# A change to a kernel

A Trainium2 kernel in Tile for eight cores. Each change is traced through the code before it is run; then its result is given, and at the end why.

## The inputs

From the reference program:

~~~python
kernel_name = 'mk_xattn_ffn_d1_seqx_r2_272f84'
~~~

The reference program's inputs, by name, type and shape, before any split over the cores:

~~~text
x: bfloat16 [2, 1024, 2048]
ctx_4096: bfloat16 [2, 2048, 2048]
L0_xattn_x1_scale: bfloat16 [1]
L0_xattn_x1_zp: bfloat16 [1]
L0_xattn_x2_scale: bfloat16 [1]
L0_xattn_x2_zp: bfloat16 [1]
L0_ffn_W_base: bfloat16 [2048, 2048]
L0_ffn_b_base: bfloat16 [2048]
L0_ffn_W_router: bfloat16 [8, 2048]
L0_ffn_lora_A: bfloat16 [8, 16, 2048]
L0_ffn_lora_B: bfloat16 [8, 2048, 16]
~~~

## The kernel

This version passes the check below.

~~~python
from contextlib import ExitStack
import concourse.bass as bass
import concourse.tile as tile
from concourse import mybir
from concourse.masks import make_identity
from concourse.libnrt import PhysicalAddress, get_dma_mask_from_physical, logical_to_physical_core_id
BF = mybir.dt.bfloat16
FP16 = mybir.dt.float16
F32 = mybir.dt.float32
U32 = mybir.dt.uint32
OP = mybir.AluOpType
AF = mybir.ActivationFunctionType
ET = mybir.EngineType
def input_shard_spec():
    return {
        "x": ("core_a", ("core_b", "hbm"), None),
        "ctx_4096": ("core_a", None, None),
        "L0_ffn_lora_A": (None, None, ("core_a", "core_b", "hbm")),
        "L0_ffn_W_router": (None, ("core_a", "core_b", "hbm")),
    }
def kernel(tc, ins, outs):
    nc = tc.nc
    x = ins["x"][:].flatten_outer_dims()
    ctx = ins["ctx_4096"][:].flatten_outer_dims()
    W = ins["L0_ffn_W_base"][:]
    bvec = ins["L0_ffn_b_base"][:]
    Wr = ins["L0_ffn_W_router"][:]
    lA = ins["L0_ffn_lora_A"][:].rearrange("e r d -> (e r) d")
    lB = ins["L0_ffn_lora_B"][:]
    out = outs[0][:].flatten_outer_dims()
    outv = out.rearrange("(r t p) d -> t p r d", r=8, t=2)
    NK = 16
    groups = [list(range(8))]
    def after(a, b):
        tc.add_manual_dep(
            a.ins,
            b.ins.name,
            mybir.DependencyInfo(mybir.DependencyClass.Sync, mybir.DependencyReason.DATA),
            reason="order",
        )
    with (
        tc.sbuf_pool(name="big", bufs=1) as big,
        tc.sbuf_pool(name="sm", bufs=1) as sm,
        tc.psum_pool(name="ps", bufs=8) as psp,
        tc.manual_schedule(engines={ET.PE, ET.DVE, ET.Activation, ET.Pool, ET.SP}),
    ):
        xs = [sm.tile([128, 2048], BF, name=f"xs{t}") for t in range(2)]
        qs = sm.tile([128, 4], BF, name="qs")
        qn = ("L0_xattn_x1_scale", "L0_xattn_x2_scale", "L0_xattn_x1_zp", "L0_xattn_x2_zp")
        for c in range(4):
            (nc.scalar if c % 2 else nc.sync).dma_start(
                out=xs[0][:, 512 * c : 512 * c + 512], in_=x[0:128, 512 * c : 512 * c + 512]
            )
        def load_q(i, eng):
            eng.dma_start(out=qs[:, i : i + 1], in_=ins[qn[i]][:].partition_broadcast(128))
        load_q(0, nc.gpsimd)
        load_q(1, nc.gpsimd)
        load_q(2, nc.scalar)
        ctxs = [big.tile([128, 2, 2048], BF, name=f"ctx{p}") for p in range(8)]
        ctx_loads = []
        def load_ctx(k):
            ctx_loads.append(nc.sync.dma_start(out=ctxs[k // 2][:, k % 2, :], in_=ctx[128 * k : 128 * k + 128, :]))
        load_ctx(0)
        load_q(3, nc.sync)
        nc.sync.dma_start(out=xs[1][:], in_=x[128:256, :])
        pid = nc.sync.partition_id()
        Wn = big.tile([128, 2, 2048], BF, name="Wn")
        def load_w(ob):
            n = 32 if ob else 64
            for i in range(128 // n):
                nc.sync.dma_start(
                    out=Wn[n * i : n * i + n, ob, :], in_=W[bass.ds(pid * n + 1024 * ob + 8 * n * i, n), :]
                )
        lBn = sm.tile([128, 2, 8, 16], BF, name="lBn")
        lAn = sm.tile([128, 256], BF, name="lAn")
        Wrn = sm.tile([8, 256], BF, name="Wrn")
        load_ctx(1)
        load_w(0)
        load_w(1)
        load_ctx(2)
        load_ctx(3)
        lb = [(0, 0), (0, 1), (1, 0), (1, 1), (1, 2), (1, 3)]
        for k in range(4, 10):
            load_ctx(k)
            ob, i = lb[k - 4]
            n = 32 if ob else 64
            nc.sync.dma_start(
                out=lBn[n * i : n * i + n, ob],
                in_=lB[:, bass.ds(pid * n + 1024 * ob + 8 * n * i, n), :].rearrange("e o r -> o e r"),
            )
        nc.sync.dma_start(out=lAn[:], in_=lA)
        nc.sync.dma_start(out=Wrn[:], in_=Wr)
        for k in range(10, NK):
            load_ctx(k)
        bias = sm.tile([128, 2048], BF, name="bias")
        bias_loads = []
        def load_bias(c0, c1):
            bias_loads.append(nc.sync.dma_start(out=bias[:, c0:c1], in_=bvec[c0:c1].partition_broadcast(128)))
        load_bias(512, 2048)
        identb = sm.tile([128, 128], BF, name="identb")
        ident16 = sm.tile([128, 128], FP16, name="ident16")
        iota8 = sm.tile([128, 8], F32, name="iota8")
        mhalf = sm.tile([128, 1], F32, name="mhalf")
        sh = sm.tile([128, 4], F32, name="sh")
        st1 = sm.tile([128, 21], F32, name="st1b")
        warm = sm.tile([128, 1], F32, name="warm")
        nc.gpsimd.memset(mhalf[:], -0.5)
        nc.scalar.activation(warm[:], mhalf[:], AF.Identity, bias=mhalf[:], scale=1.0)
        make_identity(nc, ident16[:])
        nc.gpsimd.tensor_copy(identb[:], ident16[:])
        nc.gpsimd.memset(st1[:, 18:19], 512.0)
        for e in range(8):
            nc.gpsimd.memset(iota8[:, e : e + 1], float(e))
        sc = sm.tile([128, 4], F32, name="sc")
        inv = sm.tile([128, 2], F32, name="inv")
        zo = sm.tile([128, 2], F32, name="zo")
        nzo = sm.tile([128, 2], F32, name="nzo")
        s12 = sm.tile([128, 1], F32, name="s12")
        nsz = sm.tile([128, 1], F32, name="nsz")
        ssq = sm.tile([128, 1], F32, name="ssq")
        def scalars():
            nc.vector.tensor_copy(sc[:, 0:2], qs[:, 0:2])
            nc.vector.tensor_scalar(zo[:, 0:1], qs[:, 2:3], 1024.0, None, OP.add)
            nc.vector.reciprocal(inv[:], sc[:, 0:2])
            nc.vector.tensor_scalar(zo[:, 1:2], qs[:, 3:4], 1024.0, None, OP.add)
            nc.vector.tensor_scalar(nzo[:], zo[:], -1.0, None, OP.mult)
            nc.vector.tensor_tensor(s12[:], sc[:, 0:1], sc[:, 1:2], OP.mult)
            nc.vector.tensor_tensor(nsz[:], s12[:], nzo[:, 1:2], OP.mult)
        xqT = [sm.tile([128, NK, 128], FP16, name=f"xqT{t}") for t in range(2)]
        x1 = [sm.tile([128, 2048], F32, name=f"x1_{t}") for t in range(2)]
        xq = [sm.tile([128, 2048], FP16, name=f"xq{t}") for t in range(2)]
        st = [sm.tile([128, 4, 6], F32, name=f"st{t}") for t in range(4)]
        mv = [sm.tile([128, 2], F32, name=f"mv{t}") for t in range(4)]
        ve = [sm.tile([128, 1], F32, name=f"ve{t}") for t in range(4)]
        rs = [sm.tile([128, 1], F32, name=f"rs{t}") for t in range(4)]
        nm = [sm.tile([128, 1], F32, name=f"nm{t}") for t in range(4)]
        B = [sm.tile([128, 1], F32, name=f"B{t}") for t in range(2)]
        def x_bn(t, c):
            dst = st1[:, 6 * c : 6 * c + 6] if t else st[0][:, c, :]
            nc.vector.bn_stats(dst, xs[t][:, 512 * c : 512 * c + 512])
        def x1_part_act():
            src = xs[1][:, 1536:2048]
            junk = x1[1][:, 0:512]
            nc.scalar.activation(sh[:, 0:1], src[:, 0:1], AF.Identity, scale=-1.0)
            nc.scalar.activation(junk, src, AF.Identity, bias=sh[:, 0:1], scale=1.0, accum_out=sh[:, 1:2])
            nc.scalar.activation(junk, src, AF.Square, bias=sh[:, 0:1], scale=1.0, accum_out=sh[:, 2:3])
        def x1_part_stats():
            nc.vector.scalar_tensor_tensor(sh[:, 3:4], sh[:, 1:2], 1.0 / 512, sh[:, 1:2], OP.mult, OP.mult)
            nc.vector.scalar_tensor_tensor(st1[:, 19:20], sh[:, 1:2], 1.0 / 512, sh[:, 0:1], OP.mult, OP.subtract)
            nc.vector.tensor_tensor(st1[:, 20:21], sh[:, 2:3], sh[:, 3:4], OP.subtract)
        def rstd(i):
            nc.vector.bn_aggr(mv[i][:], st1[:] if i == 1 else st[i][:])
            if i < 2:
                nc.vector.tensor_scalar(ve[i][:], mv[i][:, 1:2], 1e-5, ssq[:], OP.add, OP.mult)
            else:
                nc.vector.tensor_scalar(ve[i][:], mv[i][:, 1:2], 1e-5, None, OP.add)
            nc.gpsimd.tensor_tensor(rs[i][:], ve[i][:], mhalf[:], OP.pow)
        def x_b(t):
            nc.vector.scalar_tensor_tensor(B[t][:], mv[t][:, 0:1], rs[t][:], zo[:, 0:1], OP.mult, OP.subtract)
        def x_q(t, k0, n):
            sl = slice(128 * k0, 128 * (k0 + n))
            nc.vector.tensor_scalar(xq[t][:, sl], xs[t][:, sl], rs[t][:], B[t][:], OP.mult, OP.subtract)
            nc.vector.tensor_scalar(xq[t][:, sl], xq[t][:, sl], 1024.0, 1279.0, OP.max, OP.min)
        def tr(src, k0, n):
            pt = psp.tile([128, n, 128], FP16, name="ps", tag="ps")
            for k in range(n):
                nc.tensor.transpose(pt[:, k, :], src[:, 128 * (k0 + k) : 128 * (k0 + k) + 128], ident16[:])
            return pt
        def x_ev(t, k0, n, pt, eng="a"):
            pt = pt[:, :, :]
            if eng == "v":
                nc.vector.tensor_scalar(xqT[t][:, k0 : k0 + n, :], pt, nzo[:, 0:1], None, OP.add)
                return
            nc.scalar.activation(xqT[t][:, k0 : k0 + n, :], pt, AF.Identity, bias=nzo[:, 0:1], scale=1.0)
        def x_tr(t, k0, n, eng="a"):
            x_ev(t, k0, n, tr(xq[t], k0, n), eng)
        rsum = [sm.tile([128, 1], F32, name=f"rsum{t}") for t in range(2)]
        corr = [sm.tile([128, 1], F32, name=f"corr{t}") for t in range(2)]
        def xc_rowsum(t):
            nc.scalar.activation(
                x1[t][:].bitcast(FP16)[:, 0:2048], xq[t][:], AF.Identity, bias=nzo[:, 0:1], scale=1.0, accum_out=rsum[t][:]
            )
        def xc_add(t):
            nc.vector.tensor_tensor(corr[t][:], rsum[t][:], nsz[:], OP.mult)
            if t:
                nc.scalar.activation(x1[t][:], xs[t][:], AF.Identity, bias=corr[t][:], scale=1.0)
            else:
                nc.vector.tensor_scalar(x1[t][:], xs[t][:], corr[t][:], None, OP.add)
        WTm = big.tile([128, 4, 17, 64], BF, name="WTm")
        ATm = sm.tile([128, 2, 136], BF, name="ATm")
        WTa = [big.tile([128, 8, 17 * 64], BF, name=f"WTa{j}") for j in range(4)]
        ATa = sm.tile([128, 8, 2 * 136], BF, name="ATa")
        def w_tr(ob, gs=(0, 1)):
            pts = []
            for g in gs:
                pt = psp.tile([128, 8, 2, 64], BF, name="ps", tag="ps")
                for kk in range(8):
                    k = 8 * g + kk
                    nc.tensor.transpose(
                        pt[:, kk].rearrange("p j i -> p (j i)"), Wn[:, ob, 128 * k : 128 * k + 128], identb[:]
                    )
                pts.append(pt)
            return pts
        def w_ev(ob, g, pt):
            nc.scalar.copy(
                WTm[:, 2 * ob : 2 * ob + 2, 8 * g : 8 * g + 8, :].rearrange("p j k i -> p k j i"), pt[:]
            )
        def prep_lora():
            pt = psp.tile([128, 1024], BF, name="ps", tag="ps")
            for ob in range(2):
                nc.tensor.transpose(
                    pt[:, 128 * ob : 128 * ob + 128], lBn[:, ob].rearrange("p e r -> p (e r)"), identb[:]
                )
            for kk in range(2):
                nc.tensor.transpose(pt[:, 256 + 128 * kk : 384 + 128 * kk], lAn[:, 128 * kk : 128 * kk + 128], identb[:])
                nc.tensor.transpose(
                    pt[:, 512 + 8 * kk : 520 + 8 * kk], Wrn[:, 128 * kk : 128 * kk + 128], identb[0:8, 0:8]
                )
            nc.scalar.copy(WTm[:, :, 16, :], pt[:, 0:256].rearrange("p (j i) -> p j i", j=4))
            nc.scalar.copy(ATm[:, :, 0:128], pt[:, 256:512].rearrange("p (k e) -> p k e", k=2))
            nc.scalar.copy(ATm[:, :, 128:136], pt[:, 512:528].rearrange("p (k e) -> p k e", k=2))
        def cq(k):
            src = ctxs[k // 2][:, k % 2, :]
            return src, src.bitcast(FP16)
        def cq1(k, eng):
            src, q = cq(k)
            for e, sl in eng:
                if e == "a":
                    nc.scalar.activation(q[:, sl], src[:, sl], AF.Identity, bias=zo[:, 1:2], scale=inv[:, 1:2])
                elif e == "p":
                    nc.gpsimd.tensor_scalar(q[:, sl], src[:, sl], inv[:, 1:2], zo[:, 1:2], OP.mult, OP.add)
                else:
                    nc.vector.tensor_scalar(q[:, sl], src[:, sl], inv[:, 1:2], zo[:, 1:2], OP.mult, OP.add)
        lo, hi, al = slice(0, 1024), slice(1024, 2048), slice(0, 2048)
        def cq2(k, sl=al):
            _, q = cq(k)
            nc.vector.tensor_scalar(q[:, sl], q[:, sl], 1024.0, 1279.0, OP.max, OP.min)
        pat = [[], []]
        def mm(t, k, c):
            nc.tensor.matmul(
                pat[t][c][:],
                xqT[t][:, k, :],
                cq(k)[1][:, 512 * c : 512 * c + 512],
                start=(k == 0),
                stop=(k == NK - 1),
            )
        def attn(t, k):
            for c in range(4 - t):
                if k == 0:
                    pat[t].append(psp.tile([128, 512], F32, name="ps", tag="ps"))
                mm(t, k, c)
        pw = psp.tile([128, 512], F32, name="ps", tag="ps")
        def warm_pe(n):
            for i in range(n):
                nc.tensor.matmul(pw[:], xs[0][:, 1024:1152], xs[0][:, 1024:1536], start=True, stop=True)
        warm_pe(8)
        x_bn(0, 0)
        x_bn(0, 1)
        x_bn(0, 2)
        x_bn(0, 3)
        nc.vector.tensor_tensor(ssq[:], qs[:, 0:1], qs[:, 0:1], OP.mult)
        rstd(0)
        scalars()
        cq1(0, [("a", lo), ("p", hi)])
        x_b(0)
        x_q(0, 0, 4)
        p0 = tr(xq[0], 0, 1)
        p1 = tr(xq[0], 1, 3)
        cq2(0, lo)
        x_ev(0, 0, 1, p0, "v")
        x1_part_act()
        x_ev(0, 1, 3, p1)
        cq2(0, hi)
        attn(0, 0)
        x_bn(1, 0)
        x_bn(1, 1)
        x1_part_stats()
        x_bn(1, 2)
        cq1(1, [("a", lo), ("p", hi)])
        w0 = w_tr(0)
        w_ev(0, 0, w0[0])
        w_ev(0, 1, w0[1])
        rstd(1)
        cq2(1, lo)
        cq2(1, hi)
        attn(0, 1)
        x_b(1)
        x_q(1, 0, 4)
        w10 = w_tr(1, [0])
        p0 = tr(xq[1], 0, 1)
        x_ev(1, 0, 1, p0, "v")
        p1 = tr(xq[1], 1, 3)
        x_ev(1, 1, 3, p1, "v")
        w11 = w_tr(1, [1])
        cq1(2, [("v", lo), ("p", hi)])
        cq2(2, lo)
        cq2(2, hi)
        cq1(3, [("v", al)])
        cq2(3)
        x_q(0, 4, 4)
        w_ev(1, 0, w10[0])
        w_ev(1, 1, w11[0])
        attn(1, 0)
        attn(1, 1)
        def quant(g, second=(("a", al),), one=(("p", al),)):
            cq1(g, one)
            if g == 4:
                x_ev(1, 4, 4, both[:, 4:8, :])
            cq1(g + 1, second)
            cq2(g)
            if g == 4:
                x_ev(0, 4, 4, both[:, 0:4, :], "v")
                x_q(0, 8, 8)
            cq1(g + 2, [("v", al)])
            cq2(g + 1)
            cq2(g + 2)
        attn(0, 2)
        attn(1, 2)
        x_q(1, 4, 4)
        attn(0, 3)
        both = psp.tile([128, 8, 128], FP16, name="ps", tag="ps")
        for t in range(2):
            for k in range(4):
                nc.tensor.transpose(both[:, 4 * t + k, :], xq[t][:, 512 + 128 * k : 640 + 128 * k], ident16[:])
        attn(1, 3)
        quant(4, [("p", hi), ("a", lo)], [("p", lo), ("a", hi)])
        stack = ExitStack()
        cc = stack.enter_context(
            tc.collective(replica_groups=groups, shared_outs=[ATa[:], *[w[:] for w in WTa]], sems=5)
        )
        attn(0, 4)
        attn(1, 4)
        x_tr(0, 8, 8)
        x_q(1, 8, 8)
        quant(7)
        attn(0, 5)
        attn(0, 6)
        x_tr(1, 8, 8)
        attn(1, 5)
        xc_rowsum(0)
        quant(10)
        xc_rowsum(1)
        xc_add(0)
        def bdiff(j, a, b):
            n = 64 if j < 2 else 32
            u, v = WTm[:, j, 8 * a : 8 * a + 8, 0:n], WTm[:, j, 8 * b : 8 * b + 8, 0:n]
            nc.gpsimd.tensor_tensor(u, u, v, OP.subtract)
        bdiff(1, 0, 1)
        k1 = 6
        for k in range(7, 13):
            while k1 < 0.75 * k + 0.1:
                attn(1, k1)
                k1 += 1
            attn(0, k)
            if k == 9:
                prep_lora()
                quant(13)
                xc_add(1)
        if True:
            for i, (dst, src) in enumerate(
                [(WTa[1][:], WTm[:, 1].rearrange("p k i -> p (k i)"))]
                + [(ATa[:], ATm[:].rearrange("p a b -> p (a b)"))]
                + [(WTa[j][:], WTm[:, j].rearrange("p k i -> p (k i)")) for j in (2, 3, 0)]
            ):
                if i >= 2:
                    bdiff(*((2, 1, 0), (3, 0, 1), (0, 1, 0))[i - 2])
                inc = cc.remote_dma_broadcast_einops(dst, src, remote_sem=cc.sems[i], repeat="R p f -> S p R f")
                if i == 0:
                    after(cc.last_trigger, ctx_loads[11])
                if i == 4:
                    load_bias(0, 512)
                    for b in bias_loads[1:]:
                        after(b, cc.last_trigger)
                cc.wait_inc(cc.sems[i], inc, acquire=[dst])
            stack.close()
        xfT = [sm.tile([128, NK, 128], FP16, name=f"xfT{t}", tag=f"xqT{t}") for t in range(2)]
        xf = [sm.tile([128, 2048], FP16, name=f"xf{t}", tag=f"xs{t}") for t in range(2)]
        hwT = [sm.tile([128, 128], BF, name=f"hwT{t}") for t in range(2)]
        def ln2_ev(t, c):
            sl = slice(512 * c, 512 * c + 512)
            nc.vector.scalar_tensor_tensor(x1[t][:, sl], pat[t][c][:], s12[:], x1[t][:, sl], OP.mult, OP.add)
            nc.vector.bn_stats(st[2 + t][:, c, :], x1[t][:, sl])
        def ln2_xf(t):
            rstd(2 + t)
            nc.vector.scalar_tensor_tensor(nm[2 + t][:], mv[2 + t][:, 0:1], -1.0, rs[2 + t][:], OP.mult, OP.mult)
            nc.vector.tensor_scalar(xf[t][:, 0:1024], x1[t][:, 0:1024], rs[2 + t][:], nm[2 + t][:], OP.mult, OP.add)
            nc.scalar.activation(
                xf[t][:, 1024:2048], x1[t][:, 1024:2048], AF.Identity, bias=nm[2 + t][:], scale=rs[2 + t][:]
            )
        def ln2_tr(t, h):
            pt = tr(xf[t], 8 * h, 8)
            if h == 0:
                nc.vector.tensor_copy(xfT[t][:, 0:8, :], pt[:])
            else:
                nc.scalar.copy(xfT[t][:, 8:16, :], pt[:])
        def addbias(t, j=None):
            sl = slice(0, 2048) if j is None else slice(512 * j, 512 * j + 512)
            nc.gpsimd.tensor_tensor(x1[t][:, sl], x1[t][:, sl], bias[:, sl], OP.add)
        ph = [None, None]
        def lora_h(t, ks):
            if 0 in ks:
                ph[t] = psp.tile([128, 136], F32, name="ps", tag="ps")
            for k in ks:
                nc.tensor.matmul(
                    ph[t][:],
                    xfT[t][:, k, :],
                    ATa[:, k // 2, 136 * (k % 2) : 136 * (k % 2) + 136],
                    start=(k == 0),
                    stop=(k == NK - 1),
                )
        def small(n, t, shape, dt=F32):
            return sm.tile(shape, dt, name=f"{n}_{t}")
        hw = [sm.tile([128, 8, 16], BF, name=f"hw{t}") for t in range(2)]
        def router(t, mid=None):
            lg = small("lg", t, [128, 8])
            nc.vector.tensor_copy(lg[:], ph[t][:, 128:136])
            mx = small("mx", t, [128, 8])
            nc.vector.max(mx[:], lg[:])
            ix = small("ix", t, [128, 8], U32)
            d = small("d", t, [128, 1])
            nc.vector.tensor_tensor(d[:], mx[:, 1:2], mx[:, 0:1], OP.subtract)
            e = small("e", t, [128, 1])
            nc.scalar.activation(e[:], d[:], AF.Exp)
            nc.vector.max_index(ix[:], mx[:], lg[:])
            ixf = small("ixf", t, [128, 2])
            nc.vector.tensor_copy(ixf[:], ix[:, 0:2])
            den = small("den", t, [128, 1])
            nc.vector.tensor_scalar(den[:], e[:], 1.0, 0.5, OP.add, OP.mult)
            p0 = small("p0", t, [128, 1])
            nc.vector.reciprocal(p0[:], den[:])
            p1 = small("p1", t, [128, 1])
            nc.vector.tensor_tensor(p1[:], p0[:], e[:], OP.mult)
            if mid:
                mid()
            w0 = small("w0", t, [128, 8])
            nc.vector.tensor_scalar(w0[:], iota8[:], ixf[:, 0:1], p0[:], OP.is_equal, OP.mult)
            w1 = small("w1", t, [128, 8])
            nc.vector.tensor_scalar(w1[:], iota8[:], ixf[:, 1:2], p1[:], OP.is_equal, OP.mult)
            w = small("ws", t, [128, 8])
            nc.vector.tensor_tensor(w[:], w0[:], w1[:], OP.add)
            nc.vector.tensor_tensor(
                hw[t][:],
                ph[t][:, 0:128].rearrange("p (e r) -> p e r", e=8),
                w[:].unsqueeze(2).to_broadcast([128, 8, 16]),
                OP.mult,
            )
        def hw_t(t):
            pt = psp.tile([128, 128], BF, name="ps", tag="ps")
            nc.tensor.transpose(pt[:], hw[t][:].rearrange("p e r -> p (e r)"), identb[:])
            nc.scalar.copy(hwT[t][:], pt[:])
        osb = [sm.tile([128, 2048], BF, name=f"osb{t}", tag=f"xq{t}") for t in range(2)]
        comb = [sm.tile([128, 8, 128], FP16, name="comb0")[:]]
        lo8, hi8 = slice(0, 8), slice(8, 16)
        def acomb(eng, i, a, b, op):
            eng.tensor_tensor(comb[i], xfT[a[0]][:, a[1], :], xfT[b[0]][:, b[1], :], op)
        def wcols(j, k0, n, u=None):
            v = WTa[j][:, :, 64 * k0 : 64 * (k0 + n)]
            if u is None:
                return v
            return v.rearrange("p r (k i) -> p r k i", i=64)[:, :, :, 32 * u : 32 * u + 32]
        def bcomb(eng, dst, a, u=None, k0=0, n=8):
            n = 1 if dst[1] == 2 else n
            o = wcols(dst[0], 8 * dst[1] + k0, n, u)
            eng.tensor_tensor(o, o, wcols(a[0], 8 * a[1] + k0, n, u), OP.add)
        def bank(u=None):
            return psp.tile([128, 512 if u is None else 256], F32, name="ps", tag="ps")
        def wk(j, k, u):
            c = 64 * k if u is None else 64 * k + 32 * u
            return WTa[j][:, :, c : c + (64 if u is None else 32)]
        def prod(ps, lhs, k0, j, h, u=None, ks=range(8), start=True, stop=False):
            for k in ks:
                nc.tensor.matmul(
                    ps[:], lhs[:, k0 + k, :], wk(j, 8 * h + k, u), start=start and k == 0, stop=stop and k == 7
                )
        def lora(ps, t, j, u=None):
            nc.tensor.matmul(ps[:], hwT[t][:], wk(j, 16, u), start=False, stop=True)
        def cols(j, u=None, h=None):
            c, w = (512 * j, 512) if u is None else (512 * j + 256 * u, 256)
            return slice(c, c + w) if h is None else slice(c + 256 * h, c + 256 * h + 256)
        def upd(t, j, src, op, u=None):
            v = x1[t][:, cols(j, u)]
            nc.vector.tensor_tensor(v, v, src[:], op)
        def padd(t, j, src, u=None):
            v = x1[t][:, cols(j, u)]
            nc.gpsimd.tensor_tensor(v, v, src, OP.add)
        def outp(ps, t, j, u=None, h=None):
            sl = cols(j, u, h)
            src = ps[:] if h is None else ps[:, 256 * h : 256 * h + 256]
            nc.vector.tensor_tensor(osb[t][:, sl], src, x1[t][:, sl], OP.add)
        order = [(0, 1280, 256), (0, 512, 512), (0, 1536, 512), (1, 1024, 256)]
        order += [(1, 0, 256), (1, 256, 256), (0, 0, 256), (0, 256, 256), (1, 512, 256), (1, 768, 256)]
        order += [(1, 1280, 256), (0, 1024, 256), (1, 1536, 256), (1, 1792, 256)]
        flat = [c[:].rearrange("p a b -> p (a b)") for c in ctxs]
        recv = []
        n512, room = 0, 4096 * sum(w == 512 for _, _, w in order)
        for t, o, w in order:
            at = room if w == 256 else 4096 * n512
            recv.append(flat[at // 4096][:, at % 4096 : at % 4096 + 8 * w].rearrange("p (r f) -> p r f", r=8))
            if w == 256:
                room += 2048
            else:
                n512 += 1
        def send(cc, i):
            t, o, w = order[i]
            mine = osb[t][:, o : o + w]
            total = 3 * 16 + 4 * 8
            for arm in tc.SwitchCoreId([ET.Pool, ET.SP], n=256):
                rank = arm.logical % 8
                if rank:
                    dst = logical_to_physical_core_id(arm.logical - rank, arm.node_id_4)
                    mask = get_dma_mask_from_physical(arm.pa.phys, dst)
                    pd = PhysicalAddress.from_phys(dst, node_id=arm.node_id_4)
                    cc.remote_dma(
                        recv[i][:, rank, :],
                        mine,
                        remote_sem=cc.sems[i],
                        pid=pd.pnc,
                        routing_id=pd.rid,
                        dma_engine_mask=mask,
                    )
                else:
                    if i == 0:
                        cc.wait_entry_barrier(synchronizes=[recv[0]])
                    own = {0: (1, 0), 1: ()}.get(i, (i,))
                    for t_, o_, w_ in [order[n] for n in own]:
                        nc.sync.dma_start(
                            out=outv[t_][:, 0, o_ : o_ + w_], in_=osb[t_][:, o_ : o_ + w_]
                        )
                    cc.wait_inc(cc.sems[i], total, acquire=[recv[i]])
                    nc.sync.dma_start(out=outv[t][:, 1:8, o : o + w], in_=recv[i][:, 1:8, :])
        def halves(ps, t, j, i):
            for h in range(2):
                outp(ps, t, j, h=h)
                send(cc, i + h)
        while k1 < 12:
            attn(1, k1)
            k1 += 1
        for c in range(4):
            for k in range(13, 16):
                mm(0, k, c)
            ln2_ev(0, c)
        ln2_xf(0)
        while k1 < 13:
            attn(1, k1)
            k1 += 1
        for c in range(3):
            for k in range(13, 16):
                mm(1, k, c)
        pat[1].append(psp.tile([128, 512], F32, name="ps", tag="ps"))
        for k in range(NK):
            mm(1, k, 3)
            if k == 9:
                ln2_tr(0, 0)
            if k == 12:
                ln2_tr(0, 1)
        pool, dve = nc.gpsimd, nc.vector
        acomb(pool, 0, (0, lo8), (0, hi8), OP.add)
        lora_h(0, range(16))
        m3 = bank()
        prod(m3, xfT[0], 0, 1, 0, stop=True)
        for c in range(4):
            ln2_ev(1, c)
        for j in (1, 2, 3):
            addbias(0, j)
        router(0)
        ln2_xf(1)
        upd(0, 1, m3, OP.add)
        upd(1, 1, m3, OP.add)
        m5 = bank()
        prod(m5, comb[0], 0, 1, 1)
        g2 = bank(1)
        prod(g2, xfT[0], 0, 2, 0, 1)
        prod(g2, xfT[0], 8, 2, 1, 1, start=False)
        hw_t(0)
        g3 = bank(1)
        prod(g3, xfT[0], 0, 3, 0, 1)
        prod(g3, xfT[0], 8, 3, 1, 1, start=False)
        p1 = tr(xf[1], 8, 8)
        nc.scalar.copy(xfT[1][:, 8:16, :], p1[:])
        lora(m5, 0, 1)
        p0 = tr(xf[1], 0, 8)
        nc.scalar.copy(xfT[1][:, 0:8, :], p0[:])
        lora(g2, 0, 2, 1)
        lora(g3, 0, 3, 1)
        n3 = bank(0)
        prod(n3, xfT[0], 0, 3, 0, 0, stop=True)
        for t in range(2):
            cc2 = sm.tile([128, 2, 8, 128], FP16, name=f"comb12_{t}", tag=f"xs{t}")
            comb += [cc2[:, 0], cc2[:, 1]]
        outp(m5, 0, 1)
        outp(g2, 0, 2, 1)
        outp(g3, 0, 3, 1)
        upd(0, 0, m5, OP.subtract)
        acomb(dve, 1, (1, lo8), (1, hi8), OP.add)
        upd(0, 3, n3, OP.add, 0)
        lora_h(1, range(16))
        n5 = bank(0)
        prod(n5, comb[0], 0, 3, 1, 0)
        lora(n5, 0, 3, 0)
        addbias(1, 2)
        addbias(1, 1)
        acomb(pool, 4, (0, hi8), (1, hi8), OP.subtract)
        stack = ExitStack()
        cc = stack.enter_context(tc.collective(replica_groups=groups, shared_outs=recv, sems=len(order)))
        send(cc, 0)
        acomb(pool, 3, (1, lo8), (0, lo8), OP.subtract)
        send(cc, 1)
        snaps = big.tile([128, 2, 768], F32, name="snap", tag="Wn")
        snap, snap1 = snaps[:, 0, 0:512], snaps[:, 1, 0:512]
        nap, nap1 = snaps[:, 0, 512:768], snaps[:, 1, 512:768]
        n4 = bank(0)
        prod(n4, xfT[1], 8, 2, 1, 0, stop=True)
        def n5_out():
            outp(n5, 0, 3, 0)
        router(1, n5_out)
        nc.scalar.copy(nap, n4[:])
        addbias(1, 0)
        padd(1, 2, nap, 0)
        upd(1, 3, n3, OP.add, 0)
        upd(0, 2, n5, OP.subtract, 0)
        acomb(dve, 2, (0, lo8), (1, hi8), OP.add)
        send(cc, 2)
        padd(0, 2, nap, 0)
        addbias(0, 0)
        n2 = bank(0)
        prod(n2, comb[1], 0, 2, 0, 0)
        m4 = bank()
        prod(m4, xfT[1], 8, 0, 1, ks=range(4))
        hw_t(1)
        prod(m4, xfT[1], 8, 0, 1, ks=range(4, 8), stop=True)
        nc.scalar.copy(snap, m4[:])
        lora(n2, 1, 2, 0)
        bcomb(dve, (1, 1), (0, 0))
        m2 = bank()
        prod(m2, comb[1], 0, 0, 0)
        lora(m2, 1, 0)
        outp(n2, 1, 2, 0)
        padd(1, 0, snap)
        send(cc, 3)
        padd(0, 0, snap)
        bcomb(dve, (0, 1), (1, 1))
        halves(m2, 1, 0, 4)
        bcomb(dve, (1, 2), (0, 2))
        bcomb(dve, (3, 2), (2, 2), 0)
        bcomb(dve, (1, 0), (1, 1))
        m1 = bank()
        prod(m1, comb[2], 0, 1, 1, stop=True)
        nc.scalar.copy(snap1, m1[:])
        padd(0, 0, snap1)
        padd(1, 1, snap1)
        upd(1, 3, n2, OP.subtract, 0)
        for h in range(2):
            m7 = bank(0)
            for k in range(8):
                nc.tensor.matmul(
                    m7[:], comb[4][:, k, :], wk(0, 8 + k, None)[:, 4 * h : 4 * h + 4], start=k == 0, stop=False
                )
            nc.tensor.matmul(m7[:], hwT[0][:], wk(1, 16, None)[:, 4 * h : 4 * h + 4], start=False, stop=True)
            sl = slice(256 * h, 256 * h + 256)
            dve.tensor_tensor(osb[0][:, sl], m7[:], x1[0][:, sl], OP.add)
            send(cc, 6 + h)
        upd(1, 1, m2, OP.subtract)
        bcomb(dve, (3, 1), (2, 0), 0, 0, 4)
        addbias(1, 3)
        m6 = bank()
        prod(m6, comb[3], 0, 1, 0)
        lora(m6, 1, 1)
        halves(m6, 1, 1, 8)
        bcomb(dve, (3, 1), (2, 0), 0, 4, 4)
        f2 = bank(1)
        prod(f2, xfT[1], 0, 2, 0, 1)
        prod(f2, xfT[1], 8, 2, 1, 1, start=False)
        lora(f2, 1, 2, 1)
        bcomb(dve, (2, 1), (3, 1), 0)
        outp(f2, 1, 2, 1)
        send(cc, 10)
        bcomb(dve, (3, 0), (3, 1), 0)
        n1 = bank(0)
        prod(n1, comb[2], 0, 3, 1, 0, stop=True)
        nc.scalar.copy(nap1, n1[:])
        padd(0, 2, nap1, 0)
        padd(1, 3, nap1, 0)
        n7 = bank(0)
        prod(n7, comb[4], 0, 2, 1, 0)
        lora(n7, 0, 3, 0)
        outp(n7, 0, 2, 0)
        send(cc, 11)
        n6 = bank(0)
        prod(n6, comb[3], 0, 3, 0, 0)
        lora(n6, 1, 3, 0)
        outp(n6, 1, 3, 0)
        send(cc, 12)
        f3 = bank(1)
        prod(f3, xfT[1], 0, 3, 0, 1)
        prod(f3, xfT[1], 8, 3, 1, 1, start=False)
        lora(f3, 1, 3, 1)
        outp(f3, 1, 3, 1)
        send(cc, 13)
        stack.close()
~~~

## The check

Each version is built for the chip and then run in the instruction-level simulator with its race detector on. The run must end, and the outputs must be finite and agree with the reference within bounds. A version can fail by a data race, a semaphore race, a deadlock, NaN or inf, wrong values, a read of memory that it has not written, or a refusal by the build. The simulator fills memory that was never written with NaN and refuses most reads of bytes that still belong to an earlier tile. Tile gives a tile its slot at its first write; tiles of one tag take their slots in the order in which the code first writes them, while other ready work may be reordered; a deadlock over slots is found when the kernel is built. The race detector takes semaphore waits and drains, with what follows from them, as order. Queue order serves between TensorE's matmuls and transposes, except in the row-tile case below; on another engine it does not order a compute instruction's write after an earlier compute instruction's read, whatever the distance. It also counts as data races, when nothing orders them, two engines on one PSUM bank and 32-partition quadrant, reads included; two matmuls from different row tiles of one tiling mode into one bank and quadrant; and two Pool instructions in which different Q7 cores both read or both write the same 16 partitions, the cores being counted from each operand's start partition. A wait on an engine's compute instruction covers its earlier compute instructions. Most reads of SBUF or PSUM bytes last written under another tensor's name are refused, padding included.

## Change 1, to the kernel above

~~~diff
--- before.py
+++ after.py
@@ -194,12 +194,17 @@
             pts = []
             for g in gs:
                 pt = psp.tile([128, 8, 2, 64], BF, name="ps", tag="ps")
-                for kk in range(8):
-                    k = 8 * g + kk
-                    nc.tensor.transpose(
-                        pt[:, kk].rearrange("p j i -> p (j i)"), Wn[:, ob, 128 * k : 128 * k + 128], identb[:]
-                    )
                 pts.append(pt)
+            for h in (0, 1) if ob == 0 else (None,):
+                p = slice(0, 128) if h is None else slice(64 * h, 64 * h + 64)
+                for g, pt in zip(gs, pts):
+                    for kk in range(8):
+                        k = 8 * g + kk
+                        nc.tensor.transpose(
+                            pt[:, kk].rearrange("p j i -> p (j i)")[:, p],
+                            Wn[p, ob, 128 * k : 128 * k + 128],
+                            identb[p, p],
+                        )
             return pts
         def w_ev(ob, g, pt):
             nc.scalar.copy(
~~~

### Trace

1. The diff in order.
   - Hunk, first part: the inner `for kk in range(8)` loop is taken out of `for g in gs`. Both `pt` tiles (tag "ps", [128, 8, 2, 64] BF, 2048 bytes per partition, one bank) are now created and appended first.
   - Hunk, second part: a loop over `h`. It is `(0, 1)` when `ob == 0` and `(None,)` otherwise. Inside it are loops over `g` and `kk`.
   - Operands: output `pt[:, kk]...[:, p]`, input `Wn[p, ob, 128*k : 128*k+128]`, identity `identb[p, p]`.
   - No semaphore, pool, tag or SBUF size changes.

2. Trips of the callers. `w_tr(0)` has gs=(0, 1), giving two banks, call them P (g=0) and Q (g=1). The new order is h=0: P kk 0..7 (k 0..7), Q kk 0..7 (k 8..15); then h=1: P kk 0..7, Q kk 0..7. This makes 32 transposes where there were 16. `w_tr(1, [0])` and `w_tr(1, [1])` have h=None, so p = 0:128, and each issues the same 8 transposes as before with the full identity. For ob=1 nothing differs.

3. Are the shapes and values right? For h=0 the input is [64, 128] on partitions 0..63, the identity is `identb[0:64, 0:64]`, and the output is [128, 64] at columns 0..63 of slot kk. For h=1 the input is partitions 64..127, the identity is `identb[64:128, 64:128]`, which lies on the diagonal and so is a true 64x64 identity, and the output is columns 64..127. Column c of slot kk is row c of Wn, as before. `w_ev` reads `pt[:]` whole, and every column is written by one of the halves. Input and identity start on the same partition, 0 or 64, both legal row starts. The values hold.

4. Do the half-width outputs break the word rule for 2-byte transposes, or lose data by clearing bits? Slot kk starts at byte 256·kk and the halves at 256·kk and 256·kk + 128. Both are multiples of 4, with 64 elements each, an even unit-step run. The Trainium skill's PSUM page says each element then lands at its own address and that the transpose overwrites; only bits are cleared, not bytes. The h=1 writes leave the h=0 bytes in place. This closes.

5. Does the slot order change? Slots go by first write. P is first written by h=0, g=0, kk=0 and Q by h=0, g=1, kk=0, both before any later "ps" tile. The order P, Q is the old order. The tiles stay live until `w_ev(0, 0, ...)` and `w_ev(0, 1, ...)`, which follow as before. No cycle over slots arises.

6. Is each Wn half written before its read? `load_w(0)` has n=64, so two DMAs fill `Wn[0:64, 0, :]` and `Wn[64:128, 0, :]` under the name Wn. The h=0 transposes depend on the first, the h=1 transposes on the second. Both are tracked accesses on the same tile, so waits on the loads are generated. `identb` is written by the Pool copy and read in parts of the same tile. This closes too.

7. Which part of the array does each transpose use? A transpose is a matmul with K = the input's partitions. With h=0, K=64 starting at partition 0, the row tile is rows 0..63. With h=1, K=64 starting at 64, the row tile is rows 64..127. Both belong to the same tiling mode of 64 rows and 128 output columns. The old transposes had K=128, the whole array, so no two row tiles existed there.

8. Do different row tiles meet in one bank? Take slot kk=0 of P. h=0, kk=0 writes bytes 0..127 on partitions 0..127, so all four quadrants of bank P. h=1, kk=0 writes bytes 128..255 of the same bank on the same four quadrants, from the other row tile. The bytes are disjoint, but the skill's PSUM page says that two TensorE writes from different row tiles into one bank and quadrant collide, and asks for software synchronisation. The check counts exactly this pair.

9. Does anything order h=0's writes to P before h=1's? Candidates:
   - Queue order on TensorE: the check excepts it across row tiles.
   - The eight h=0 transposes into Q between them: they are on the same lower row tile and no wait is attached to them for P. Distance is not a wait.
   - The wait of h=1 on the second Wn DMA: that DMA is on the SP queue and depends on no transpose, so its completion says nothing of h=0's.
   - A wait on ScalarE or VectorE: `w_ev(0, 0, ...)` comes only after all 32 transposes, so no reader of P or Q stands between the halves.
   - A manual dependency: `after` is used only for `cc.last_trigger`, context loads and bias loads.
   - A full-array matmul in between: none; `attn(0, 0)` precedes and `attn(0, 1)` follows.
   
   Nothing remains. The same pair exists in Q: h=0, kk=7 of Q at bytes 1792..1919 against h=1, kk=0 of Q at bytes 128..255, with eight P transposes between and again no wait.

10. Does the passing code have a similar pair that would excuse it? In `prep_lora` the `Wrn` transposes have K=8 at partition 0, beside K=128 transposes. Those differ in tiling mode and none starts at a second row position, so that is not the same case. The remaining edge is entry and exit: K=128 matmuls before and after use other banks or are separated by `w_ev`, which gives no further suspicion.

11. Weighing. Values, alignment, slots and loads hold. The one fault is the pair of row tiles 0 and 64 writing bank P, and likewise bank Q, with only queue order between them. It is present on every schedule, because `w_tr(0)` always issues h=0 and then h=1 with no wait on TensorE's own completion. The forecast is a data race reported on the PSUM bank of the first `w_tr(0)` tile.

Verdict before the run: it fails with a data race (chance of passing: 6 in 100).

### Result

The version failed with a data race.

~~~text
concourse.bass_interp.WorkerRaceCondition: Worker process crashed during simulation: 1 (exit code 1), 2 (exit code 1), 3 (exit code 1), 4 (exit code 1), 5 (exit code 1), 6 (exit code 1), 7 (exit code 1), 8 (exit code 1)
Worker 1 raised bass_rust.PsumBankConflict: PSUM bank conflict (core 0): PE WRITE(ps_290) and the earlier PE WRITE(ps_290) both use PSUM bank 4, partitions 0-31, and nothing orders them: the earlier instruction is PE instruction #48 and engine PE is only synchronized with PE instructions through #18. PSUM collision: two Tensor Engine matmuls from different row tiles (stationary operands at SBUF partitions 0 and 64, tiling mode 64x128) write the same PSUM bank quadrant (partitions 0-127 and 0-127) without ordering. The PE array runs different row tiles of one tiling mode concurrently; on trn2 t [cut]
Prior Instruction I-299 :  PE Matmult out=[dt.bfloat16@ps_290_set+896:[[1024, 128], [1, 64]]] in=[dt.bfloat16@identb_163_set:[[128, 64], [1, 64]], dt.bfloat16@Wn_128_set+896:[[4096, 64], [1, 128]]] start_tensor_calc=True stop_tensor_calc=True is_transpose=True tile_size=(64, 128) tile_position=(0, 0) ldweights=False  layer=timed_kernel
Current Instruction I-308 :  PE Matmult out=[dt.bfloat16@ps_290_set+64:[[1024, 128], [1, 64]]] in=[dt.bfloat16@identb_163_set+8256:[[128, 64], [1, 64]], dt.bfloat16@Wn_128_set+262144:[[4096, 64], [1, 128]]] start_tensor_calc=True stop_tensor_calc=True is_transpose=True tile_size=(64, 128) tile_position=(64, 0) ldweights=False  layer=timed_kernel
Prior Instruction Traceback:
File "kernel.py", line 285, in kernel
w0 = w_tr(0)
File "kernel.py", line 203, in w_tr
nc.tensor.transpose(
~~~

## Trying a fix

Steps 8 and 9 found it: I-299, `h=0` at `kk=7` (+896, row position 0), and I-308, `h=1` at `kk=0` (+64, position 64), write ps_290, bank 4. The same pair exists in the other tile. Each row half needs its own bank; the message is cut.

~~~diff
--- before.py
+++ after.py
@@ -202,5 +202,7 @@
                         k = 8 * g + kk
                         nc.tensor.transpose(
-                            pt[:, kk].rearrange("p j i -> p (j i)")[:, p],
+                            pt[:, kk].rearrange("p j i -> p (j i)")
+                            if h is None
+                            else pts[h][:].rearrange("p a j i -> p (a j) i")[:, k, :],
                             Wn[p, ob, 128 * k : 128 * k + 128],
                             identb[p, p],
@@ -208,4 +210,7 @@
             return pts
         def w_ev(ob, g, pt):
+            if ob == 0:
+                nc.scalar.copy(WTm[:, g, 0:16, :], pt[:].rearrange("p a j i -> p (a j) i"))
+                return
             nc.scalar.copy(
                 WTm[:, 2 * ob : 2 * ob + 2, 8 * g : 8 * g + 8, :].rearrange("p j k i -> p k j i"), pt[:]
~~~

Each half now fills one tile: 16 blocks of 64 BF columns, 2048 bytes, exactly one bank. No bank meets both row tiles. `w_ev(0, g, ...)` copies half g to `WTm[:, g, 0:16, :]`, the same destination values as before, by two copies of the same size. Tile count and first-write order stay as before. The remaining risk is a second fault around half-array transposes that the first report hid; that seems small. Chance of passing: 90 in 100.

The patched version passed the check.

The run confirms that the detector accepts the split transposes once each row half has its own bank; the patched version was not run on a chip. The try says that each row half needs its own bank; that is too strong, since a real wait between the halves would also meet the rule. The patch cures the fault without adding a wait, and keeps the 32 half-height transposes. It gives up only the grouping of the first block's tiles by `g`: each copy of `w_ev` now takes one half over k 0..15. No other place needs the same change.

## Why change 1 failed

The deciding rule is in the check, and on the Trainium skill's PSUM page: row tiles of one tiling mode need synchronisation before sharing a bank and quadrant. Before the change the input `Wn[:, ob, ...]` with the whole `identb[:]` gave K = 128, so each transpose used all rows, no second row tile existed, and queue order sufficed.

On a chip that page measured error 1004 or wrong sums for overlapping row tiles. It also says matmuls start and complete in program order. Whether a pair eight transposes apart overlaps is not run, so harm is unclear.

The trace in hindsight. The cause and the outcome were both reached. Steps 8 and 9 decided it, the first by finding the two row tiles in one bank, the second by excluding each candidate wait; both hold. Step 10 is wrong in its last clause. `pw`, `p0`, `p1`, the four `pat[0]` tiles and the two tiles of `w_tr(0)` make nine tiles in eight slots. The `pat[0]` tiles stay live, so at least one tile of `w_tr(0)` reuses a bank of `pw`, `p0` or `p1`, and no `w_ev` stands between. That adds no fault, because those K = 128 instructions are not another row tile of the 64-row mode. The failing run confirms tiling mode 64x128 from step 7. It did not reach the second pair, in the g=1 tile; the patched version has neither, since its two tiles go by row half. Its pass supports steps 3 and 4 on values and alignment for half-height transposes, though with other output offsets: slots of 128 bytes instead of halves of a 256-byte slot.

To carry over. When a transpose or matmul is split along its input partitions, take the row tile from each half's start partition, and look for a real wait or an explicit drain between halves that write one PSUM bank and quadrant, or give each half its own bank; disjoint columns and intervening TensorE matmuls and transposes do not by themselves supply that order to the check.
